# A change to a kernel

A Trainium2 kernel in raw Bass. Each change is traced through the code before it is run; then its result is given, and at the end why.

## The inputs

From the reference program:

~~~python
kernel_name = 'mk_perceiver_d1_seqx_r2_40a6de'
~~~

The reference program's inputs, by name, type and shape:

~~~text
x: float32 [4, 128, 512]
ctx_1024: float32 [4, 2048, 512]
L0_xattn_Wq: float32 [512, 512]
L0_xattn_bq: float32 [512]
L0_xattn_Wk: float32 [512, 512]
L0_xattn_bk: float32 [512]
L0_xattn_Wv: float32 [512, 512]
L0_xattn_bv: float32 [512]
L0_xattn_Wo: float32 [512, 512]
L0_xattn_bo: float32 [512]
L0_attn_Wq: float32 [512, 512]
L0_attn_Wk: float32 [512, 512]
L0_attn_Wv: float32 [512, 512]
L0_attn_Eq: float32 [129, 32]
L0_attn_Ek: float32 [129, 32]
L0_attn_Ev: float32 [129, 32]
L0_ffn_Wq: float32 [512, 512]
L0_ffn_bq: float32 [512]
L0_ffn_Wk: float32 [512, 512]
L0_ffn_bk: float32 [512]
L0_ffn_Wv: float32 [512, 512]
L0_ffn_bv: float32 [512]
L0_ffn_Wp: float32 [512, 512]
L0_ffn_bp: float32 [512]
L0_ffn_Wr: float32 [15, 512]
L0_ffn_br: float32 [15]
L0_ffn_Ws: float32 [2, 512]
L0_ffn_bs: float32 [2]
L0_ffn_temperature: float32 [16, 1, 1]
L0_ffn_query_embedding: float32 [16, 1, 32]
~~~

## The kernel

This version passes the check below. Parts that the changes do not touch are left out, as marked.

~~~python
from contextlib import ExitStack
import concourse.bass as bass
import numpy as np
from concourse import mybir
F32 = mybir.dt.float32
F32R = mybir.dt.float32r
BF16 = mybir.dt.bfloat16
ACT = mybir.ActivationFunctionType
ALU = mybir.AluOpType
AX = mybir.AxisListType
P = 128
B = 4
D = 512
C = D // P
H = 16
HD = D // H
J = P // HD
G = B * C
SK = 2048
T = SK // P
NR = 15
NG = NR + 2
EPS = 1e-5
SCALE = float(HD) ** -0.5
def program(nc, a, out):
    with ExitStack() as ctx:
        def sb(name, shape, dt=F32):
            return ctx.enter_context(nc.sbuf_tensor(name, shape, dt))
        def sem(name):
            return ctx.enter_context(nc.semaphore(name))
        x_res = sb("x_res", [P, B, D])
        with ExitStack() as first:
            q_blk = first.enter_context(nc.sbuf_tensor("q_blk", [P, G, 2 * P], F32))
            odd_hi = first.enter_context(nc.sbuf_tensor("odd_hi", [P, C, D], F32R))
            odd_lo = first.enter_context(nc.sbuf_tensor("odd_lo", [P, C, D], F32R))
# ... lines 36 to 38 left out
        x_hi = sb("x_hi", [P, C, D], F32R)
        x_lo = sb("x_lo", [P, C, D], F32R)
# ... lines 41 to 49 left out
        ident = sb("ident", [P, P])
# ... lines 51 to 58 left out
        stats = sb("stats", [P, B, 6])
        mean_var = sb("mean_var", [P, B, 2])
        rstd = sb("rstd", [P, B])
        temp = sb("temp", [P, H])
        soft = sb("soft", [P, 3, H])
# ... lines 64 to 68 left out
        b_gate = sb("b_gate", [P, NG])
        gate = sb("gate", [P, B, NG])
        gtmp = sb("gtmp", [P, B, 8])
        top8 = sb("top8", [P, B, 8])
        ps = ctx.enter_context(nc.psum_tensor("ps", [P, 8, 512], F32))
        def half(n, lo, hi):
            return s_buf[:, n, lo:hi, :].rearrange("p (c a) q -> p c (a q)", a=4)
        def as_bf16(t, n):
            return t.rearrange("p a q -> p (a q)").bitcast(BF16)[:, 0:n]
        LAG_S, LAG_AV, BURST = 2, 18, 4
        E = 1024
        pieces = s_buf[:, :, :, :].rearrange("p n (e a) q -> p n e (a q)", e=8)
        ctx_parts = ((x_hi, x_lo), (odd_hi, odd_lo))
        def v_of(t):
            return v_buf[:, t % 2]
        def k_step(t, i):
            return i if t == 0 else 8 * t - 4 + i
        def v_step(t, b):
            return min(8 * t + 8, 8 * T - 4) + b
        def dve_pieces(t):
            return 2 if t < T - 1 else 4
        def piece(t, p, n=1):
            return pieces[:, t % 2, p:p + n, :]
        y_ln0, y_ln = v_buf[:, 1], v_buf[:, 0]
        x_t0, wq_raw, wk_raw, wv_raw = (half(0, 16 * n, 16 * n + 16) for n in range(4))
# ... lines 94 to 104 left out
        SPLIT = 2
        def exp2_count(b):
            return H * min(b + 1, SPLIT) + max(b + 1 - SPLIT, 0)
        names = """x_in wq_in wk_in wv_in cols_in bv_in bo_in tab_in ctx_in ctx_hi ctx_lo wkv_hi wkv_lo wraw_in wsplit_hi wsplit_lo
            tab_steps x_hi_done x_lo_done rel_in small_in
            ident_done qmul_done qzero stats_done mv_done var_done std_done rstd_done ln_done tr_done q_psum qadd_done qblk_done xb_done
            pos_mul pos_done
            kv_psum kv_evac v_ready s_psum s_evac max_done m_steps m_psum m_sbuf sub_dve sub_pool exp_done
            sum_done z_steps r_sbuf r_psum attn_dve attn_pool av_done
# ... lines 114 to 126 left out
        WEIGHTS = [("Wo1", "kv_psum", 8 * T - 8), ("Wq2", "kv_psum", 8 * T), ("Wk2", "wo_psum", B), ("Wv2", "q2_psum", C),
                   ("Wq3", "k2_psum", C), ("Wk3", "v2_psum", B), ("Wv3", "q3_psum", B), ("Wp3", "k3_psum", C)]
        @block.sync
        def _(sp):
            def load(dst, src, name):
                sp.dma_start(dst, src).then_inc(s[name], 16)
            x_rows = a["x"].rearrange("b q e -> q b e")
            load(x_res[:], x_rows, "x_in")
            load(wq_raw, a["Wq1"], "wq_in")
            load(cols[:], a["cols"], "cols_in")
            load(wk_raw, a["Wk1"], "wk_in")
            load(raw[:], a["ctxT"][0], "ctx_in")
            load(tab_raw[:, 0, 0:2 * P - 1], a["EkTab"], "tab_in")
            load(tab_raw[:, 1, 0:2 * P - 1], a["EqTab"], "tab_in")
            load(wv_raw, a["Wv1"], "wv_in")
            load(bv_all, a["bv1"].partition_broadcast(P), "bv_in")
            load(eq_rel, a["EqRel"], "rel_in")
            load(ek_rel, a["EkRel"], "rel_in")
            load(bo_all, a["bo1"].partition_broadcast(P), "bo_in")
            def ctx_load(t):
                sp.wait_ge(s["ctx_hi"], C * t)
                sp.wait_ge(s["ctx_lo"], C * t)
                load(raw[:], a["ctxT"][t], "ctx_in")
            ctx_load(1)
            load(temp[:], a["temp"].partition_broadcast(P), "small_in")
            load(w_gate[:], a["Wg"], "small_in")
            load(b_gate[:], a["bg"].partition_broadcast(P), "small_in")
            for t in range(2, T):
                ctx_load(t)
            def weight_load(n):
                if n == 0:
                    sp.wait_ge(s["ctx_hi"], C * T)
                    sp.wait_ge(s["ctx_lo"], C * T)
                else:
                    sp.wait_ge(s["wsplit_lo"], n)
                load(raw[:], a[WEIGHTS[n][0]], "wraw_in")
            def pack(dst, parts, done, landed):
                sp.wait_ge(s[done], C)
                for r in range(3):
                    for j in range(J):
                        load(dst[r * HD:(r + 1) * HD, j * 2048:(j + 1) * 2048],
                             parts[j * HD:(j + 1) * HD, r].rearrange("p c n -> p (c n)"), landed)
            for n in range(4):
                weight_load(n)
            pack(q_pack, q_parts, "ql", "qpack_in")
            weight_load(4)
            pack(k_pack, k_parts, "kl", "kpack_in")
            weight_load(5)
            sp.wait_ge(s["rq_psum"], 16)
            load(ev_rel, a["EvRel"], "ev_in")
            weight_load(6)
            sp.wait_ge(s["ev2"], 4)
            load(bias3, a["bias3"].rearrange("(o n) e -> o n e", o=1).broadcast_to([P, 4, D]), "b3_in")
            weight_load(7)
            for b in range(B):
                sp.wait_ge(s["fin_done"], b + 1)
                sp.dma_start(out[b], x_res[:, b, :]).then_inc(s["out_done"], 16)
            sp.wait_ge(s["out_done"], 16 * B)
        @block.tensor
        def _(pe):
            mm = nc.tensor.matmul
            PARTS = ((0, 0), (0, 1), (1, 0))
            x_parts, w_parts = (x_hi, x_lo), (w_hi, w_lo)
            def transposes(y, banks, k):
                for c in range(C):
                    for b in range(B):
                        if c == 0:
                            pe.wait_ge(s["ln_done"], B * k + b + 1)
                        last = nc.tensor.transpose(ps[:, banks + c, b * P:(b + 1) * P], y[:, b, c * P:(c + 1) * P], ident[:])
                    last.then_inc(s["tr_done"], 1)
            def proj_t(slot, bank, done, hg, low_ready=None, x_parts=x_parts):
                for n, (u, v) in enumerate(PARTS):
                    if n == 2 and low_ready is not None:
                        pe.wait_ge(s["ctx_lo"], low_ready)
                    for c in range(C):
                        last = mm(ps[:, bank, :], w_parts[v][:, slot, c, hg * P:(hg + 1) * P], x_parts[u][:, c, :],
                                  start=n + c == 0, stop=n == 2 and c == C - 1)
                last.then_inc(done, 1)
            def proj_n(slot, bank, done, b, x_parts=x_parts):
                for n, (u, v) in enumerate(PARTS):
                    for c in range(C):
                        last = mm(ps[:, bank, :], x_parts[u][:, c, b * P:(b + 1) * P], w_parts[v][:, slot, c, :],
                                  start=n + c == 0, stop=n == 2 and c == C - 1)
                last.then_inc(done, 1)
            def out_proj(slot, bank, done, b):
                for n, (u, v) in enumerate(PARTS):
                    for c in range(C):
                        last = mm(ps[:, bank, :], x_parts[u][:, b, c * P:(c + 1) * P], w_parts[v][:, slot, c, :],
                                  start=n + c == 0, stop=n == 2 and c == C - 1)
                last.then_inc(done, 1)
            def weight_ready(n):
                pe.wait_ge(s["wsplit_lo"], n + 1)
            def project_k(t, i):
                if k_step(t, i) > 0:
                    pe.wait_ge(s["kv_evac"], k_step(t, i))
                if i == 0:
                    pe.wait_ge(s["ctx_hi"], C * t + C)
                if t == 0:
                    pe.wait_ge(s["wkv_lo"], 1)
                proj_t(0, 0, s["kv_psum"], i, low_ready=C * t + C if i == 0 else None, x_parts=ctx_parts[t % 2])
            def project_v(t, b):
                pe.wait_ge(s["kv_evac"], v_step(t, b))
                if t == 0:
                    pe.wait_ge(s["wkv_lo"], 2)
                proj_n(1, 0, s["kv_psum"], b, x_parts=ctx_parts[t % 2])
            def score(m):
                t, p = divmod(m, 8)
                c, b = divmod(p, 4)
                if m == 0:
                    pe.wait_ge(s["qblk_done"], 8)
                else:
                    pe.wait_ge(s["s_evac"], m)
# ... lines 239 to 246 left out
            def attend(n):
# ... lines 248 to 255 left out
                for i in range(2):
                    hg = 2 * c + i
                    for j in range(J):
                        h = hg * J + j
                        last = mm(ps[j * HD:(j + 1) * HD, 4 + b, hg * P:(hg + 1) * P],
                                  v_of(t)[:, b, h * HD:(h + 1) * HD], probs[:, j // 2, i, :, j % 2],
                                  start=t == 0 and hg == 0, stop=t == T - 1 and hg == C - 1, skip_group_check=True)
                last.then_inc(s["av_done"], 1)
            pe.wait_ge(s["ident_done"], 2)
            transposes(y_ln0, 4, 0)
            pe.wait_ge(s["wq_in"], 16)
            pe.wait_ge(s["x_hi_done"], C)
            for hg in range(C):
                for c in range(C):
                    last = mm(ps[:, 4 + hg, :], wq_raw[:, c, hg * P:(hg + 1) * P], x_t0[:, c, :],
                              start=c == 0, stop=c == C - 1)
                last.then_inc(s["q_psum"], 1)
            for n in range(8 * T + LAG_AV):
                t, i = divmod(n, 8)
# ... lines 275 to 283 left out
            weight_ready(0)
            for b in range(B):
                pe.wait_ge(s["x_lo_done"], b + 1)
                out_proj(0, b, s["wo_psum"], b)
            transposes(y_ln, 4, 1)
            weight_ready(1)
            pe.wait_ge(s["x_lo_done"], 2 * C)
            for hg in range(C):
                pe.wait_ge(s["x1_done"], hg + 1)
                proj_t(1, hg, s["q2_psum"], hg)
            weight_ready(2)
            for hg in range(C):
                proj_t(0, 4 + hg, s["k2_psum"], hg)
# ... lines 297 to 300 left out
            def relative(parts, pack, psum_done, drained):
                for n in range(16):
                    drained(n)
                    for i in range(8):
                        r = 8 * n + i
                        rows = pack[0:3 * HD, :].rearrange("p (n q) -> p n q", q=P)[:, :, r]
                        for u in range(3):
                            last = mm(ps[:, n % 8, i * 64:(i + 1) * 64], parts[:, u, P - 1 - r:2 * P - 1 - r], rows,
                                      start=u == 0, stop=u == 2, skip_group_check=True)
                    last.then_inc(psum_done, 1)
            def rk_free(n):
                if n < 4:
                    pe.wait_ge(s["v2_evac"], n + 1)
                elif n < 8:
                    pe.wait_ge(s["kf_evac"], n - 3)
                else:
                    pe.wait_ge(s["rk_evac"], n - 7)
            def rq_free(n):
                if n < 8:
                    pe.wait_ge(s["rk_evac"], 8 + n + 1)
                else:
                    pe.wait_ge(s["rq_evac"], n - 7)
# ... lines 323 to 328 left out
            def logits(b):
                for hg in range(C):
                    g = b * C + hg
                    if g < 4:
                        pe.wait_ge(s["rq_evac"], 8 + g + 1)
                    else:
                        pe.wait_ge(s["lg_done"], g - 3)
                    for j in range(J):
                        mm(ps[:, hg, j * P:(j + 1) * P], s_buf[:, 1, (j * C + hg) * B + b, :], ident[:],
                           start=j == 0, stop=False, is_transpose=True, skip_group_check=True)
                    mm(ps[:, hg, :], k_t[:, hg, b * P:(b + 1) * P], blocks[:, g].rearrange("p j m -> p (j m)"),
                       start=False, stop=True, skip_group_check=True).then_inc(s["lg_psum"], 1)
            def attention_t(b):
                pe.wait_ge(s["exp2"], exp2_count(b))
                for hg in range(C):
                    g = b * C + hg
                    if g < 4:
                        pe.wait_ge(s["rq_evac"], 12 + g + 1)
                    else:
                        pe.wait_ge(s["at_done"], g - 3)
                    for j in range(J):
                        last = nc.tensor.transpose(ps[:, 4 + hg, j * P:(j + 1) * P], lg[:, j * C + hg, b, :], ident[:])
                    last.then_inc(s["at_psum"], 1)
# ... lines 352 to 375 left out
                for hg in range(C):
                    last = nc.tensor.transpose(ps[:, b, hg * P:(hg + 1) * P], k_t[:, b, hg * P:(hg + 1) * P], ident[:])
                last.then_inc(s["back_psum"], 1)
            transposes(y_ln, 4, 2)
            pe.wait_ge(s["x_lo_done"], 3 * C)
            weight_ready(4)
            for b in range(B):
# ... lines 383 to 398 left out
            def logits3(b):
                bank = 4 * (b % 2)
                if b == 0:
                    pe.wait_ge(s["v3_done"], B)
                    pe.wait_ge(s["q3t_evac"], C)
                if b >= 2:
                    pe.wait_ge(s["sub3"], b - 1)
                for hg in range(C):
                    mm(ps[:, bank + hg, :], s_buf[:, 1, 32 + 4 * hg + b, :],
                       blocks[:, b * C + hg].rearrange("p j m -> p (j m)"), start=True, stop=True).then_inc(s["lg3_psum"], 1)
            def attention3_t(b):
                pe.wait_ge(s["exp3"], b + 1)
                if b < 2:
                    pe.wait_ge(s["sub3"], b + 3)
                else:
                    pe.wait_ge(s["at3_done"], C * (b - 1))
                for hg in range(C):
                    g = b * C + hg
                    for j in range(J):
                        last = nc.tensor.transpose(ps[:, 4 * (b % 2) + hg, j * P:(j + 1) * P], s_buf[:, 0, g * J + j, :],
                                                   ident[:])
                    last.then_inc(s["at3_psum"], 1)
# ... lines 421 to 449 left out
        @block.scalar
        def _(act):
            copy = nc.scalar.copy
            def ln_std(k):
                act.wait_ge(s["var_done"], k + 1)
                nc.scalar.activation(rstd[:], rstd[:], ACT.Sqrt).then_inc(s["std_done"], 1)
            def weight_hi(n):
                act.wait_ge(s["wraw_in"], 16 * (n + 1))
                act.wait_ge(s[WEIGHTS[n][1]], WEIGHTS[n][2])
                copy(w_hi[:, n % 2], raw[:]).then_inc(s["wsplit_hi"], 1)
            def ctx_split(t, b):
                if b == 0:
                    act.wait_ge(s["ctx_in"], 16 * t + 16)
                if t >= 2:
                    act.wait_ge(s["kv_psum"], v_step(t - 2, b) + 1)
                rows = slice(b * P, (b + 1) * P)
                copy(ctx_parts[t % 2][0][:, :, rows], raw[:, :, rows]).then_inc(s["ctx_hi"], 1)
            def k_copy(t, i):
                act.wait_ge(s["kv_psum"], k_step(t, i) + 1)
                if t > 0:
                    act.wait_ge(s["s_psum"], 8 * t - 4 if i < 2 else 8 * t)
                nc.scalar.activation(k_t[:, i, :], ps[:, 0, :], ACT.Identity,
                                     bias=cols[:, 1, i:i + 1]).then_inc(s["kv_evac"], 1)
            def v_copy(t, b):
                act.wait_ge(s["kv_psum"], v_step(t, b) + 1)
                if t >= 2:
                    act.wait_ge(s["av_done"], 8 * (t - 2) + 4 + b + 1)
                copy(v_of(t)[:, b, :], ps[:, 0, :]).then_inc(s["kv_evac"], 1)
            def s_copy(m):
                t, p = divmod(m, 8)
                act.wait_ge(s["s_psum"], m + 1)
                if m == 8:
                    act.wait_ge(s["pos_done"], 1)
                if t >= 2:
                    act.wait_ge(s["av_done"], m - 15)
                copy(piece(t, p).rearrange("p e (u n) -> p (e u) n", u=2), ps[:, 2:4, :]).then_inc(s["s_evac"], 1)
            def exp(k):
                t, p = divmod(k, 8)
                if p < 6:
                    act.wait_ge(s["sub_dve"], 3 * t + p // 2 + 1)
                else:
                    act.wait_ge(s["sub_pool"], t + 1)
                nc.scalar.activation(piece(t, p), piece(t, p), ACT.Exp).then_inc(s["exp_done"], 1)
            ln_std(0)
            for c in range(C):
                act.wait_ge(s["tr_done"], c + 1)
                copy(x_t0[:, c, :], ps[:, 4 + c, :]).then_inc(s["x_hi_done"], 1)
            act.wait_ge(s["wk_in"], 16)
            copy(w_hi[:, 0], wk_raw).then_inc(s["wkv_hi"], 1)
            for b in range(B):
                ctx_split(0, b)
            act.wait_ge(s["wv_in"], 16)
            copy(w_hi[:, 1], wv_raw).then_inc(s["wkv_hi"], 1)
            act.wait_ge(s["qadd_done"], 2)
            for hg in range(C):
                act.wait_ge(s["q_psum"], hg + 1)
                for v in range(2):
                    dst = q_blk[:, hg::C, :].rearrange("p b (q v) -> p b q v", v=2)[:, :, :, v]
                    nc.scalar.activation(dst, ps[:, 4 + hg, :].rearrange("p (b q) -> p b q", b=B), ACT.Identity,
                                         bias=q_add[:, v, hg:hg + 1], scale=q_mul[:, v:v + 1]).then_inc(s["qblk_done"], 1)
            act.wait_ge(s["cols_in"], 16)
            act.wait_ge(s["tab_steps"], 8)
            act.wait_ge(s["ln_done"], B)
            act.wait_ge(s["wkv_lo"], 2)
            FIRST_EXP = 2 * (LAG_S + 9) + 1
            def exp_in(slot):
                t, p = divmod(slot - FIRST_EXP, 16)
                if 0 <= t < T and p < 8:
                    exp(8 * t + p)
# ... lines 519 to 531 left out
                    s_copy(n - LAG_S)
                if n == 8 * T + LAG_S:
                    weight_hi(0)
            def split_hi(c, bank):
                copy(x_hi[:, c, :], ps[:, bank, :]).then_inc(s["x_hi_done"], 1)
            for b in range(B):
                act.wait_ge(s["av_done"], 8 * (T - 1) + 4 + b + 1)
                split_hi(b, 4 + b)
            weight_hi(1)
            act.wait_ge(s["soft_a"], 1)
            nc.scalar.activation(soft[:, 1], soft[:, 0], ACT.Exp).then_inc(s["soft_b"], 1)
            act.wait_ge(s["soft_b"], 1)
            nc.scalar.activation(soft[:, 2], soft[:, 1], ACT.Ln, bias=1.0).then_inc(s["soft_c"], 1)
            ln_std(1)
            for c in range(C):
                act.wait_ge(s["tr_done"], C + c + 1)
                split_hi(c, 4 + c)
            weight_hi(2)
            for hg in range(C):
                act.wait_ge(s["q2_psum"], hg + 1)
                copy(k_t[:, hg, :], ps[:, hg, :]).then_inc(s["q2_evac"], 1)
                act.wait_ge(s["q2_evac"], hg + 1)
                copy(q_parts[:, 0, hg, :], k_t[:, hg, :]).then_inc(s["qh"], 1)
            for hg in range(C):
                act.wait_ge(s["qr"], hg + 1)
                copy(q_parts[:, 1, hg, :], q_rest[:, hg, :]).then_inc(s["qm"], 1)
            weight_hi(3)
            kf = v_buf[:, 0]
            for hg in range(C):
                act.wait_ge(s["k2_psum"], hg + 1)
                copy(kf[:, hg, :], ps[:, 4 + hg, :]).then_inc(s["kf_evac"], 1)
                act.wait_ge(s["kf_evac"], hg + 1)
                copy(k_parts[:, 0, hg, :], kf[:, hg, :]).then_inc(s["kh"], 1)
# ... lines 565 to 576 left out
            def exp2(b):
                if b >= SPLIT:
                    act.wait_ge(s["sub2"], b - SPLIT + 1)
                    part = lg[:, :, b, :]
                    nc.scalar.activation(part, part, ACT.Exp, scale=SCALE).then_inc(s["exp2"], 1)
                    return
                act.wait_ge(s["neg2"], b + 1)
                for n in range(H):
                    part = lg[:, n, b, :]
                    key = slice(b * H + n, b * H + n + 1)
                    nc.scalar.activation(part, part, ACT.Exp, bias=neg_max[:, key], scale=SCALE,
                                         accum_out=rsum[:, key]).then_inc(s["exp2"], 1)
            def at_copy(b):
                for hg in range(C):
                    act.wait_ge(s["at_psum"], C * b + hg + 1)
                    copy(probs_t[:, C * b + hg, :, :], ps[:, 4 + hg, :]).then_inc(s["at_done"], 1)
# ... lines 593 to 601 left out
            for b in range(B):
                act.wait_ge(s["av2"], b + 1)
                copy(k_t[:, b, :], ps[:, b, :]).then_inc(s["ot2_evac"], 1)
            act.wait_ge(s["ev2"], 4)
            ev_part = ps[:, 4:8, :].rearrange("p a n -> p (a n)").rearrange("p (q g j) -> p g q j", g=G, j=J)
            for i in (2, 3):
                for j in range(J):
                    copy(ev_half[j * HD:(j + 1) * HD, :, :, i - 2],
                         ev_part[i * HD:(i + 1) * HD, :, :, j]).then_inc(s["ev_copied"], 1)
            ln_std(2)
            for c in range(C):
                act.wait_ge(s["tr_done"], 2 * C + c + 1)
                split_hi(c, 4 + c)
            weight_hi(6)
            act.wait_ge(s["q3_bias"], B)
            nc.scalar.activation(s_buf[:, 1, 16:32, :], s_buf[:, 1, 0:16, :], ACT.Square).then_inc(s["q3_sq"], 1)
            act.wait_ge(s["q3_ss"], 1)
            nc.scalar.activation(rsum[:], rsum[:], ACT.Sqrt).then_inc(s["q3_rt"], 1)
            for hg in range(C):
                act.wait_ge(s["k3_psum"], hg + 1)
                for j in range(J // 2, J):
                    rows = slice(j * HD, (j + 1) * HD)
                    nc.scalar.activation(blocks[rows, hg::C, j, :], ps[rows, 4 + hg, :].rearrange("p (b q) -> p b q", b=B),
                                         ACT.Identity, bias=cols[rows, 2, hg:hg + 1]).then_inc(s["k3_blocks_act"], 1)
            weight_hi(7)
            act.wait_ge(s["q3t_psum"], 1)
            for c in range(C):
                copy(s_buf[:, 1, 32 + 4 * c:36 + 4 * c, :], ps[:, 4 + c, :]).then_inc(s["q3t_evac"], 1)
            def exp3(b):
                act.wait_ge(s["sub3"], b + 1)
                part = s_buf[:, 0, b * H:(b + 1) * H, :]
                nc.scalar.activation(part, part, ACT.Exp, scale=SCALE).then_inc(s["exp3"], 1)
            def at3_copy(b):
                for hg in range(C):
                    act.wait_ge(s["at3_psum"], C * b + hg + 1)
                    copy(probs_t[:, C * b + hg, :, :], ps[:, 4 * (b % 2) + hg, :]).then_inc(s["at3_done"], 1)
# ... lines 638 to 654 left out
        def _(pool):
# ... lines 656 to 671 left out
            def v_bias(t, b):
                pool.wait_ge(s["kv_evac"], v_step(t, b) + 1)
                v = v_of(t)[:, b, :]
                pool.tensor_tensor(v, v, bv_all, ALU.add).then_inc(s["v_ready"], 1)
            def ctx_split(t, b):
                pool.wait_ge(s["ctx_hi"], B * t + b + 1)
                rows = slice(b * P, (b + 1) * P)
                hi, lo = ctx_parts[t % 2]
                pool.tensor_tensor(lo[:, :, rows], raw[:, :, rows], hi[:, :, rows],
                                   ALU.subtract).then_inc(s["ctx_lo"], 1)
            def weight_lo(n):
                pool.wait_ge(s["wsplit_hi"], n + 1)
                pool.tensor_tensor(w_lo[:, n % 2], raw[:], w_hi[:, n % 2], ALU.subtract).then_inc(s["wsplit_lo"], 1)
            def spread(t, n):
                return t[:, :].rearrange("p (o q u) -> p o q u", o=1, u=1).broadcast_to([P, n, P, 2])
            def pairs(t, p, n):
                return piece(t, p, n).rearrange("p e (u q v) -> p (e u) q v", q=P, v=2)
            def subtract(t):
                pool.wait_ge(s["m_sbuf"], t + 1)
                part = pairs(t, 6, 2)
                pool.tensor_tensor(part, part, spread(m_all, 8), ALU.subtract).then_inc(s["sub_pool"], 1)
            def normalise(t):
                pool.wait_ge(s["r_sbuf"], t + 1)
                for p in range(dve_pieces(t), 8):
                    part = pairs(t, p, 1)
                    pool.tensor_tensor(part, part, spread(r_all, 4), ALU.mult).then_inc(s["attn_pool"], 1)
            def between(t):
                for b in range(B):
                    if t + 2 < T:
                        ctx_split(t + 2, b)
                    v_bias(t, b)
            for b in range(B):
                ctx_split(1, b)
            for t in range(T):
# ... lines 706 to 709 left out
                normalise(t)
            pool.wait_ge(s["ln_done"], B)
            pool.wait_ge(s["bo_in"], 16)
            bo = bo_all.rearrange("p (o e) -> p o e", o=1).broadcast_to([P, B, D])
            pool.tensor_tensor(x_res[:], x_res[:], bo, ALU.add).then_inc(s["xb_done"], 1)
            pool.wait_ge(s["s_psum"], 8 * T)
            pool.wait_ge(s["kv_psum"], 8 * T)
            pool.memset(blocks[:], 0.0).then_inc(s["qzero"], 1)
            for n in range(1, 6):
                weight_lo(n)
            pool.wait_ge(s["ln_done"], 3 * B)
            pool.wait_ge(s["b3_in"], 16)
            bp = bias3[:, 3:4, :].broadcast_to([P, B, D])
            pool.tensor_tensor(x_res[:], x_res[:], bp, ALU.add).then_inc(s["xp_done"], 1)
            pool.wait_ge(s["soft_d"], 1)
            qe = bias3[:, 1, :].rearrange("p (h d) -> p h d", h=H)
            pool.tensor_tensor(qe, qe, soft[:, 0, :].rearrange("p (h o) -> p h o", o=1).broadcast_to([P, H, HD]),
                               ALU.mult).then_inc(s["qe_done"], 1)
            weight_lo(6)
            weight_lo(7)
        @block.vector
        def _(dve):
            tt = nc.vector.tensor_tensor
            def layer_norm(k, ready):
                for b in range(B):
                    ready(b)
                    nc.vector.bn_stats(stats[:, b, :], x_res[:, b, :]).then_inc(s["stats_done"], 1)
                for b in range(B):
                    dve.wait_ge(s["stats_done"], B * k + b + 1)
                    nc.vector.bn_aggr(mean_var[:, b, :], stats[:, b, :]).then_inc(s["mv_done"], 1)
                dve.wait_ge(s["mv_done"], B * (k + 1))
                nc.vector.tensor_scalar(rstd[:], mean_var[:, :, 1], EPS, None, ALU.add).then_inc(s["var_done"], 1)
                dve.wait_ge(s["std_done"], k + 1)
                nc.vector.reciprocal(rstd[:], rstd[:]).then_inc(s["rstd_done"], 1)
                dve.wait_ge(s["rstd_done"], k + 1)
                for b in range(B):
                    y = y_ln0 if k == 0 else y_ln
                    nc.vector.tensor_scalar(y[:, b, :], x_res[:, b, :], mean_var[:, b, 0:1], rstd[:, b:b + 1],
                                            ALU.subtract, ALU.mult).then_inc(s["ln_done"], 1)
            for j in range(J):
                rows = slice(j * HD, (j + 1) * HD)
                nc.vector.memset(q_mul[rows, j % 2:j % 2 + 1], SCALE).then_inc(s["qmul_done"], 1)
                nc.vector.memset(q_mul[rows, 1 - j % 2:2 - j % 2], 0.0).then_inc(s["qmul_done"], 1)
            dve.wait_ge(s["x_in"], 16)
            layer_norm(0, lambda b: None)
            dve.wait_ge(s["cols_in"], 16)
            dve.wait_ge(s["qmul_done"], 8)
            for v in range(2):
                nc.vector.tensor_scalar(q_add[:, v, :], cols[:, 0, :], q_mul[:, v:v + 1], None,
                                        ALU.mult).then_inc(s["qadd_done"], 1)
            dve.wait_ge(s["wkv_hi"], 1)
            tt(w_lo[:, 0], wk_raw, w_hi[:, 0], ALU.subtract).then_inc(s["wkv_lo"], 1)
            for b in range(B):
                dve.wait_ge(s["ctx_hi"], b + 1)
                rows = slice(b * P, (b + 1) * P)
                tt(x_lo[:, :, rows], raw[:, :, rows], x_hi[:, :, rows], ALU.subtract).then_inc(s["ctx_lo"], 1)
            dve.wait_ge(s["wkv_hi"], 2)
            tt(w_lo[:, 1], wv_raw, w_hi[:, 1], ALU.subtract).then_inc(s["wkv_lo"], 1)
            dve.wait_ge(s["rel_in"], 32)
            tt(eq_rel, eq_rel, ek_rel, ALU.mult).then_inc(s["pos_mul"], 1)
            dve.wait_ge(s["pos_mul"], 1)
            nc.vector.tensor_reduce(pos[:], eq_rel, AX.X, ALU.add).then_inc(s["pos_done"], 1)
# ... lines 772 to 777 left out
            def pairs(t, p, n):
                return piece(t, p, n).rearrange("p e (u q v) -> p (e u) q v", q=P, v=2)
            def over_pairs(t, p, n):
                return piece(t, p, n).rearrange("p e (u q v) -> p q (e u) v", q=P, v=2)
            def maximum(t, k):
                dve.wait_ge(s["s_evac"], 8 * t + 2 * k + 2)
                if k == 0 and t > 0:
                    dve.wait_ge(s["sub_dve"], 3 * t)
                nc.vector.tensor_reduce(m_ps if k == 0 else m_next[:, k % 2, :], over_pairs(t, 2 * k, 2), AX.XY,
                                        ALU.max).then_inc(s["max_done"], 1)
            def early_maximum(t, k):
                dve.wait_ge(s["max_done"], 4 * t + k + 1)
                if k == 2:
                    dve.wait_ge(s["m_steps"], 2 * t + 1)
                tt(m_ps, m_ps, m_next[:, k % 2, :], ALU.max).then_inc(s["m_steps"], 1)
            def late_maximum(t):
                dve.wait_ge(s["max_done"], 4 * t + 4)
                dve.wait_ge(s["m_steps"], 2 * t + 2)
                if t > 0:
                    dve.wait_ge(s["sub_pool"], t)
                tt(m_all[:], m_ps, m_next[:, 1, :], ALU.max).then_inc(s["m_sbuf"], 1)
                tt(m_ps, m_ps, m_next[:, 1, :], ALU.max).then_inc(s["m_psum"], 1)
            def subtract(t):
                dve.wait_ge(s["m_psum"], t + 1)
                for u in range(3):
                    part = pairs(t, 2 * u, 2)
                    tt(part, part, m_wide.broadcast_to([P, 8, P, 2]), ALU.subtract).then_inc(s["sub_dve"], 1)
            def total(t, k):
                p, n = ((0, 4), (4, 2), (6, 2))[k]
                dve.wait_ge(s["exp_done"], 8 * t + p + n)
                if k == 0 and t > 0:
                    dve.wait_ge(s["attn_dve"], t)
                nc.vector.tensor_reduce(r_ps if k == 0 else z_next[:, k % 2, :], over_pairs(t, p, n), AX.XY,
                                        ALU.add).then_inc(s["sum_done"], 1)
# ... lines 812 to 824 left out
            def normalise(t):
                dve.wait_ge(s["r_psum"], t + 1)
                for u in range(dve_pieces(t) // 2):
                    part = pairs(t, 2 * u, 2)
                    tt(part, part, r_wide.broadcast_to([P, 8, P, 2]), ALU.mult).then_inc(s["attn_dve"], 1)
# ... lines 830 to 848 left out
                if more:
                    maximum(t + 1, 2)
                    early_maximum(t + 1, 2)
            def split_lo(c, bank, n):
                dve.wait_ge(s["x_hi_done"], C * n + c + 1)
                tt(x_lo[:, c, :], ps[:, bank, :], x_hi[:, c, :], ALU.subtract).then_inc(s["x_lo_done"], 1)
            for b in range(B):
                split_lo(b, 4 + b, 1)
            dve.wait_ge(s["xb_done"], 1)
            def residual1(b):
                dve.wait_ge(s["wo_psum"], b + 1)
                tt(x_res[:, b, :], ps[:, b, :], x_res[:, b, :], ALU.add).then_inc(s["x1_done"], 1)
                dve.wait_ge(s["x1_done"], b + 1)
            layer_norm(1, residual1)
            dve.wait_ge(s["soft_c"], 1)
            nc.vector.scalar_tensor_tensor(soft[:, 0], temp[:], 0.0, soft[:, 2], ALU.max, ALU.add).then_inc(s["soft_d"], 1)
            for c in range(C):
                split_lo(c, 4 + c, 2)
            for hg in range(C):
                dve.wait_ge(s["qh"], hg + 1)
                tt(q_rest[:, hg, :], k_t[:, hg, :], q_parts[:, 0, hg, :], ALU.subtract).then_inc(s["qr"], 1)
            for hg in range(C):
                dve.wait_ge(s["qm"], hg + 1)
                tt(q_parts[:, 2, hg, :], q_rest[:, hg, :], q_parts[:, 1, hg, :], ALU.subtract).then_inc(s["ql"], 1)
            dve.wait_ge(s["qzero"], 1)
            kf = v_buf[:, 0]
            for hg in range(C):
# ... lines 876 to 894 left out
            def keys(t, b):
                return t[:, b * H:(b + 1) * H].rearrange("p (h o) -> p h o", o=1).broadcast_to([P, H, P])
# ... lines 897 to 921 left out
            for i in range(2):
                for j in range(J):
                    dst = out_t[j * HD:(j + 1) * HD, :, :, i]
                    tt(dst, ev_part[i * HD:(i + 1) * HD, :, :, j], dst, ALU.add).then_inc(s["ot2_done"], 1)
            dve.wait_ge(s["ev_copied"], 8)
            dst = out_t[:, :, :, 2:4]
            tt(dst, ev_half, dst, ALU.add).then_inc(s["ot2_done"], 1)
            dve.wait_ge(s["rinv2"], 1)
            for b in range(B):
                dve.wait_ge(s["back_psum"], b + 1)
                r = rinv[:, b * H:(b + 1) * H].rearrange("p (j c o) -> p c j o", j=J, o=1).broadcast_to([P, C, J, HD])
                tt(v_buf[:, 0, b, :].rearrange("p (c j d) -> p c j d", c=C, j=J),
                   ps[:, b, :].rearrange("p (c j d) -> p c j d", c=C, j=J), r, ALU.mult).then_inc(s["back_mul"], 1)
            def residual2(b):
                dve.wait_ge(s["back_mul"], b + 1)
                tt(x_res[:, b, :], x_res[:, b, :], v_buf[:, 0, b, :], ALU.add).then_inc(s["x2_done"], 1)
                dve.wait_ge(s["x2_done"], b + 1)
            layer_norm(2, residual2)
            for c in range(C):
                split_lo(c, 4 + c, 3)
            dve.wait_ge(s["b3_in"], 16)
            q3 = s_buf[:, 1, 0:16, :].rearrange("p (b a) n -> p b (a n)", b=B)
            q3h = s_buf[:, 1, 0:16, :].rearrange("p a n -> p (a n)").rearrange("p (n d) -> p n d", d=HD)
            sq = s_buf[:, 1, 16:32, :].rearrange("p a n -> p (a n)").rearrange("p (n d) -> p n d", d=HD)
            for b in range(B):
                dve.wait_ge(s["q3_psum"], b + 1)
                tt(q3[:, b, :], ps[:, b, :], bias3[:, 0, :], ALU.add).then_inc(s["q3_bias"], 1)
            dve.wait_ge(s["q3_sq"], 1)
            nc.vector.tensor_reduce(rsum[:], sq, AX.X, ALU.add).then_inc(s["q3_ss"], 1)
            dve.wait_ge(s["q3_rt"], 1)
            nc.vector.reciprocal(rinv[:], rsum[:]).then_inc(s["q3_rn"], 1)
            dve.wait_ge(s["q3_rn"], 1)
            r = rinv[:, :].rearrange("p (b h) -> p b h", b=B)
            tt(r, r, soft[:, 0:1, :].broadcast_to([P, B, H]), ALU.mult).then_inc(s["q3_rsp"], 1)
            for hg in range(C):
                dve.wait_ge(s["k3_psum"], hg + 1)
# ... lines 958 to 1035 left out
def kernel(**inputs):
# ... lines 1037 to 1039 left out
    def chunks(w):
        return w.reshape(C, P, -1).transpose(1, 0, 2)
    rel = np.clip(np.arange(P)[:, None] - np.arange(P)[None, :], -64, 64) + 64
    span = np.arange(2 * P - 1)
    arrays = {
# ... lines 1045 to 1052 left out
        "EkTab": np.tile(f["L0_attn_Ek"][np.clip(127 - span, -64, 64) + 64].T, (3, 1)),
        "EqTab": np.tile(f["L0_attn_Eq"][np.clip(span - 127, -64, 64) + 64].T, (3, 1)),
# ... lines 1055 to 1063 left out
    aps = {k: nc.dram_tensor("in_" + k, v.shape, mybir.dt.from_np(v.dtype), kind="ExternalInput").ap()
           for k, v in arrays.items()}
    out = nc.dram_tensor("out", (B, P, D), F32, kind="ExternalOutput").ap()
# ... lines 1067 to 1070 left out
~~~

## The check

Each version is built for the chip and then run in the instruction-level simulator with its race detector on. The run must end, and the outputs must be finite and agree with the reference within bounds. A version can fail by a data race, a semaphore race, a deadlock, NaN or inf, wrong values, a read of memory that it has not written, or a refusal by the build. The simulator fills memory that was never written with NaN and refuses most reads of bytes that still belong to an earlier tile.

## Change 1, to the kernel above

~~~diff
--- before.py
+++ after.py
@@ -69,6 +69,7 @@
         b_gate = sb("b_gate", [P, NG])
         gate = sb("gate", [P, B, NG])
         gtmp = sb("gtmp", [P, B, 8])
+        eps = gtmp[:, 0, 7:8]
         top8 = sb("top8", [P, B, 8])
         ps = ctx.enter_context(nc.psum_tensor("ps", [P, 8, 512], F32))
         def half(n, lo, hi):
@@ -107,7 +108,7 @@
             return H * min(b + 1, SPLIT) + max(b + 1 - SPLIT, 0)
         names = """x_in wq_in wk_in wv_in cols_in bv_in bo_in tab_in ctx_in ctx_hi ctx_lo wkv_hi wkv_lo wraw_in wsplit_hi wsplit_lo
             tab_steps x_hi_done x_lo_done rel_in small_in
-            ident_done qmul_done qzero stats_done mv_done var_done std_done rstd_done ln_done tr_done q_psum qadd_done qblk_done xb_done
+            ident_done qmul_done qzero stats_done mv_done eps_done std_done rstd_done ln_done tr_done q_psum qadd_done qblk_done xb_done
             pos_mul pos_done
             kv_psum kv_evac v_ready s_psum s_evac max_done m_steps m_psum m_sbuf sub_dve sub_pool exp_done
             sum_done z_steps r_sbuf r_psum attn_dve attn_pool av_done
@@ -187,17 +188,15 @@
             mm = nc.tensor.matmul
             PARTS = ((0, 0), (0, 1), (1, 0))
             x_parts, w_parts = (x_hi, x_lo), (w_hi, w_lo)
-            def transposes(y, banks, k):
+            def transposes(y, k, b):
+                pe.wait_ge(s["ln_done"], B * k + b + 1)
                 for c in range(C):
-                    for b in range(B):
-                        if c == 0:
-                            pe.wait_ge(s["ln_done"], B * k + b + 1)
-                        last = nc.tensor.transpose(ps[:, banks + c, b * P:(b + 1) * P], y[:, b, c * P:(c + 1) * P], ident[:])
-                    last.then_inc(s["tr_done"], 1)
+                    last = nc.tensor.transpose(ps[:, 4 + b, c * P:(c + 1) * P], y[:, b, c * P:(c + 1) * P], ident[:])
+                last.then_inc(s["tr_done"], 1)
             def proj_t(slot, bank, done, hg, low_ready=None, x_parts=x_parts):
                 for n, (u, v) in enumerate(PARTS):
                     if n == 2 and low_ready is not None:
-                        pe.wait_ge(s["ctx_lo"], low_ready)
+                        pe.wait_ge(s[low_ready[0]], low_ready[1])
                     for c in range(C):
                         last = mm(ps[:, bank, :], w_parts[v][:, slot, c, hg * P:(hg + 1) * P], x_parts[u][:, c, :],
                                   start=n + c == 0, stop=n == 2 and c == C - 1)
@@ -208,7 +207,7 @@
                         last = mm(ps[:, bank, :], x_parts[u][:, c, b * P:(b + 1) * P], w_parts[v][:, slot, c, :],
                                   start=n + c == 0, stop=n == 2 and c == C - 1)
                 last.then_inc(done, 1)
-            def out_proj(slot, bank, done, b):
+            def out_proj(slot, bank, done, b, x_parts=x_parts):
                 for n, (u, v) in enumerate(PARTS):
                     for c in range(C):
                         last = mm(ps[:, bank, :], x_parts[u][:, b, c * P:(c + 1) * P], w_parts[v][:, slot, c, :],
@@ -223,7 +222,7 @@
                     pe.wait_ge(s["ctx_hi"], C * t + C)
                 if t == 0:
                     pe.wait_ge(s["wkv_lo"], 1)
-                proj_t(0, 0, s["kv_psum"], i, low_ready=C * t + C if i == 0 else None, x_parts=ctx_parts[t % 2])
+                proj_t(0, 0, s["kv_psum"], i, low_ready=("ctx_lo", C * t + C) if i == 0 else None, x_parts=ctx_parts[t % 2])
             def project_v(t, b):
                 pe.wait_ge(s["kv_evac"], v_step(t, b))
                 if t == 0:
@@ -262,7 +261,8 @@
                                   start=t == 0 and hg == 0, stop=t == T - 1 and hg == C - 1, skip_group_check=True)
                 last.then_inc(s["av_done"], 1)
             pe.wait_ge(s["ident_done"], 2)
-            transposes(y_ln0, 4, 0)
+            for b in range(B):
+                transposes(y_ln0, 0, b)
             pe.wait_ge(s["wq_in"], 16)
             pe.wait_ge(s["x_hi_done"], C)
             for hg in range(C):
@@ -284,13 +284,16 @@
             weight_ready(0)
             for b in range(B):
                 pe.wait_ge(s["x_lo_done"], b + 1)
-                out_proj(0, b, s["wo_psum"], b)
-            transposes(y_ln, 4, 1)
+                out_proj(0, b, s["wo_psum"], b, x_parts=ctx_parts[1])
+                if b >= 2:
+                    transposes(y_ln, 1, b - 2)
+            for b in range(2, B):
+                transposes(y_ln, 1, b)
             weight_ready(1)
-            pe.wait_ge(s["x_lo_done"], 2 * C)
+            pe.wait_ge(s["x_hi_done"], 3 * C)
             for hg in range(C):
                 pe.wait_ge(s["x1_done"], hg + 1)
-                proj_t(1, hg, s["q2_psum"], hg)
+                proj_t(1, hg, s["q2_psum"], hg, low_ready=("x_lo_done", 2 * C))
             weight_ready(2)
             for hg in range(C):
                 proj_t(0, 4 + hg, s["k2_psum"], hg)
@@ -376,7 +379,8 @@
                 for hg in range(C):
                     last = nc.tensor.transpose(ps[:, b, hg * P:(hg + 1) * P], k_t[:, b, hg * P:(hg + 1) * P], ident[:])
                 last.then_inc(s["back_psum"], 1)
-            transposes(y_ln, 4, 2)
+            for b in range(B):
+                transposes(y_ln, 2, b)
             pe.wait_ge(s["x_lo_done"], 3 * C)
             weight_ready(4)
             for b in range(B):
@@ -450,9 +454,9 @@
         @block.scalar
         def _(act):
             copy = nc.scalar.copy
-            def ln_std(k):
-                act.wait_ge(s["var_done"], k + 1)
-                nc.scalar.activation(rstd[:], rstd[:], ACT.Sqrt).then_inc(s["std_done"], 1)
+            def ln_std(k, b):
+                act.wait_ge(s["mv_done"], B * k + b + 1)
+                nc.scalar.activation(rstd[:, b:b + 1], mean_var[:, b, 1:2], ACT.Sqrt, bias=eps).then_inc(s["std_done"], 1)
             def weight_hi(n):
                 act.wait_ge(s["wraw_in"], 16 * (n + 1))
                 act.wait_ge(s[WEIGHTS[n][1]], WEIGHTS[n][2])
@@ -490,10 +494,13 @@
                 else:
                     act.wait_ge(s["sub_pool"], t + 1)
                 nc.scalar.activation(piece(t, p), piece(t, p), ACT.Exp).then_inc(s["exp_done"], 1)
-            ln_std(0)
-            for c in range(C):
-                act.wait_ge(s["tr_done"], c + 1)
-                copy(x_t0[:, c, :], ps[:, 4 + c, :]).then_inc(s["x_hi_done"], 1)
+            act.wait_ge(s["eps_done"], 1)
+            for b in range(B):
+                ln_std(0, b)
+            for b in range(B):
+                act.wait_ge(s["tr_done"], b + 1)
+                copy(x_t0[:, :, b * P:(b + 1) * P],
+                     ps[:, 4 + b, :].rearrange("p (c q) -> p c q", c=C)).then_inc(s["x_hi_done"], 1)
             act.wait_ge(s["wk_in"], 16)
             copy(w_hi[:, 0], wk_raw).then_inc(s["wkv_hi"], 1)
             for b in range(B):
@@ -532,20 +539,27 @@
                     s_copy(n - LAG_S)
                 if n == 8 * T + LAG_S:
                     weight_hi(0)
-            def split_hi(c, bank):
-                copy(x_hi[:, c, :], ps[:, bank, :]).then_inc(s["x_hi_done"], 1)
-            for b in range(B):
-                act.wait_ge(s["av_done"], 8 * (T - 1) + 4 + b + 1)
-                split_hi(b, 4 + b)
-            weight_hi(1)
+            def split_hi(k, b):
+                act.wait_ge(s["tr_done"], B * k + b + 1)
+                if k == 1:
+                    act.wait_ge(s["kv_psum"], 8 * T)
+                copy(x_hi[:, :, b * P:(b + 1) * P],
+                     ps[:, 4 + b, :].rearrange("p (c q) -> p c q", c=C)).then_inc(s["x_hi_done"], 1)
             act.wait_ge(s["soft_a"], 1)
             nc.scalar.activation(soft[:, 1], soft[:, 0], ACT.Exp).then_inc(s["soft_b"], 1)
             act.wait_ge(s["soft_b"], 1)
             nc.scalar.activation(soft[:, 2], soft[:, 1], ACT.Ln, bias=1.0).then_inc(s["soft_c"], 1)
-            ln_std(1)
-            for c in range(C):
-                act.wait_ge(s["tr_done"], C + c + 1)
-                split_hi(c, 4 + c)
+            nc.scalar.activation(soft[:, 1], soft[:, 2], ACT.Sqrt)
+            for b in range(B):
+                act.wait_ge(s["av_done"], 8 * (T - 1) + 4 + b + 1)
+                copy(odd_hi[:, b, :], ps[:, 4 + b, :]).then_inc(s["x_hi_done"], 1)
+            weight_hi(1)
+            for b in range(B):
+                ln_std(1, b)
+                if b >= 2:
+                    split_hi(1, b - 2)
+            for b in range(B - 2, B):
+                split_hi(1, b)
             weight_hi(2)
             for hg in range(C):
                 act.wait_ge(s["q2_psum"], hg + 1)
@@ -608,10 +622,12 @@
                 for j in range(J):
                     copy(ev_half[j * HD:(j + 1) * HD, :, :, i - 2],
                          ev_part[i * HD:(i + 1) * HD, :, :, j]).then_inc(s["ev_copied"], 1)
-            ln_std(2)
-            for c in range(C):
-                act.wait_ge(s["tr_done"], 2 * C + c + 1)
-                split_hi(c, 4 + c)
+            for b in range(B):
+                ln_std(2, b)
+                if b >= 2:
+                    split_hi(2, b - 2)
+            for b in range(B - 2, B):
+                split_hi(2, b)
             weight_hi(6)
             act.wait_ge(s["q3_bias"], B)
             nc.scalar.activation(s_buf[:, 1, 16:32, :], s_buf[:, 1, 0:16, :], ACT.Square).then_inc(s["q3_sq"], 1)
@@ -713,7 +729,7 @@
             bo = bo_all.rearrange("p (o e) -> p o e", o=1).broadcast_to([P, B, D])
             pool.tensor_tensor(x_res[:], x_res[:], bo, ALU.add).then_inc(s["xb_done"], 1)
             pool.wait_ge(s["s_psum"], 8 * T)
-            pool.wait_ge(s["kv_psum"], 8 * T)
+            pool.wait_ge(s["wo_psum"], B)
             pool.memset(blocks[:], 0.0).then_inc(s["qzero"], 1)
             for n in range(1, 6):
                 weight_lo(n)
@@ -730,28 +746,33 @@
         @block.vector
         def _(dve):
             tt = nc.vector.tensor_tensor
-            def layer_norm(k, ready):
-                for b in range(B):
-                    ready(b)
-                    nc.vector.bn_stats(stats[:, b, :], x_res[:, b, :]).then_inc(s["stats_done"], 1)
-                for b in range(B):
-                    dve.wait_ge(s["stats_done"], B * k + b + 1)
-                    nc.vector.bn_aggr(mean_var[:, b, :], stats[:, b, :]).then_inc(s["mv_done"], 1)
-                dve.wait_ge(s["mv_done"], B * (k + 1))
-                nc.vector.tensor_scalar(rstd[:], mean_var[:, :, 1], EPS, None, ALU.add).then_inc(s["var_done"], 1)
-                dve.wait_ge(s["std_done"], k + 1)
-                nc.vector.reciprocal(rstd[:], rstd[:]).then_inc(s["rstd_done"], 1)
-                dve.wait_ge(s["rstd_done"], k + 1)
-                for b in range(B):
-                    y = y_ln0 if k == 0 else y_ln
-                    nc.vector.tensor_scalar(y[:, b, :], x_res[:, b, :], mean_var[:, b, 0:1], rstd[:, b:b + 1],
-                                            ALU.subtract, ALU.mult).then_inc(s["ln_done"], 1)
+            def moments(k, b):
+                nc.vector.bn_stats(stats[:, b, :], x_res[:, b, :]).then_inc(s["stats_done"], 1)
+                dve.wait_ge(s["stats_done"], B * k + b + 1)
+                nc.vector.bn_aggr(mean_var[:, b, :], stats[:, b, :]).then_inc(s["mv_done"], 1)
+            def normalised(k, b):
+                y = y_ln0 if k == 0 else y_ln
+                dve.wait_ge(s["std_done"], B * k + b + 1)
+                nc.vector.reciprocal(rstd[:, b:b + 1], rstd[:, b:b + 1]).then_inc(s["rstd_done"], 1)
+                dve.wait_ge(s["rstd_done"], B * k + b + 1)
+                nc.vector.tensor_scalar(y[:, b, :], x_res[:, b, :], mean_var[:, b, 0:1], rstd[:, b:b + 1],
+                                        ALU.subtract, ALU.mult).then_inc(s["ln_done"], 1)
+            def split_lo(k, b):
+                dve.wait_ge(s["x_hi_done"], B * (k + 1) + b + 1)
+                cols_b = slice(b * P, (b + 1) * P)
+                tt(x_lo[:, :, cols_b], ps[:, 4 + b, :].rearrange("p (c q) -> p c q", c=C), x_hi[:, :, cols_b],
+                   ALU.subtract).then_inc(s["x_lo_done"], 1)
             for j in range(J):
                 rows = slice(j * HD, (j + 1) * HD)
                 nc.vector.memset(q_mul[rows, j % 2:j % 2 + 1], SCALE).then_inc(s["qmul_done"], 1)
                 nc.vector.memset(q_mul[rows, 1 - j % 2:2 - j % 2], 0.0).then_inc(s["qmul_done"], 1)
             dve.wait_ge(s["x_in"], 16)
-            layer_norm(0, lambda b: None)
+            nc.vector.memset(eps, EPS).then_inc(s["eps_done"], 1)
+            for b in range(B):
+                moments(0, b)
+                if b >= 1:
+                    normalised(0, b - 1)
+            normalised(0, B - 1)
             dve.wait_ge(s["cols_in"], 16)
             dve.wait_ge(s["qmul_done"], 8)
             for v in range(2):
@@ -849,21 +870,26 @@
                 if more:
                     maximum(t + 1, 2)
                     early_maximum(t + 1, 2)
-            def split_lo(c, bank, n):
-                dve.wait_ge(s["x_hi_done"], C * n + c + 1)
-                tt(x_lo[:, c, :], ps[:, bank, :], x_hi[:, c, :], ALU.subtract).then_inc(s["x_lo_done"], 1)
-            for b in range(B):
-                split_lo(b, 4 + b, 1)
+            for b in range(B):
+                dve.wait_ge(s["x_hi_done"], C + b + 1)
+                tt(odd_lo[:, b, :], ps[:, 4 + b, :], odd_hi[:, b, :], ALU.subtract).then_inc(s["x_lo_done"], 1)
             dve.wait_ge(s["xb_done"], 1)
             def residual1(b):
                 dve.wait_ge(s["wo_psum"], b + 1)
                 tt(x_res[:, b, :], ps[:, b, :], x_res[:, b, :], ALU.add).then_inc(s["x1_done"], 1)
                 dve.wait_ge(s["x1_done"], b + 1)
-            layer_norm(1, residual1)
+            for b in range(B):
+                residual1(b)
+                moments(1, b)
+                if b >= 1:
+                    normalised(1, b - 1)
+                if b >= 2:
+                    split_lo(1, b - 2)
+            normalised(1, B - 1)
+            for b in range(B - 2, B):
+                split_lo(1, b)
             dve.wait_ge(s["soft_c"], 1)
             nc.vector.scalar_tensor_tensor(soft[:, 0], temp[:], 0.0, soft[:, 2], ALU.max, ALU.add).then_inc(s["soft_d"], 1)
-            for c in range(C):
-                split_lo(c, 4 + c, 2)
             for hg in range(C):
                 dve.wait_ge(s["qh"], hg + 1)
                 tt(q_rest[:, hg, :], k_t[:, hg, :], q_parts[:, 0, hg, :], ALU.subtract).then_inc(s["qr"], 1)
@@ -936,9 +962,16 @@
                 dve.wait_ge(s["back_mul"], b + 1)
                 tt(x_res[:, b, :], x_res[:, b, :], v_buf[:, 0, b, :], ALU.add).then_inc(s["x2_done"], 1)
                 dve.wait_ge(s["x2_done"], b + 1)
-            layer_norm(2, residual2)
-            for c in range(C):
-                split_lo(c, 4 + c, 3)
+            for b in range(B):
+                residual2(b)
+                moments(2, b)
+                if b >= 1:
+                    normalised(2, b - 1)
+                if b >= 2:
+                    split_lo(2, b - 2)
+            normalised(2, B - 1)
+            for b in range(B - 2, B):
+                split_lo(2, b)
             dve.wait_ge(s["b3_in"], 16)
             q3 = s_buf[:, 1, 0:16, :].rearrange("p (b a) n -> p b (a n)", b=B)
             q3h = s_buf[:, 1, 0:16, :].rearrange("p a n -> p (a n)").rearrange("p (n d) -> p n d", d=HD)
~~~

### Trace

1. The hunks in order:
- `eps = gtmp[:, 0, 7:8]`: a new name for one column of `gtmp`.
- Names: `var_done` becomes `eps_done`.
- PE `transposes(y, k, b)`: one call per batch into bank 4+b; `tr_done` counts batches.
- `proj_t`: `low_ready` is a (name, count) pair; `out_proj` takes `x_parts`; `project_k` passes the pair.
- PE first norm: loop over b.
- PE out-projection: reads `ctx_parts[1]` (`odd_hi`, `odd_lo`), interleaved with transposes; q2 waits `x_hi_done` 3C, then `x_lo_done` 2C inside.
- PE third norm: loop over b.
- ACT `ln_std(k, b)`: Sqrt of `mean_var[:, b, 1:2]` with `bias=eps`.
- ACT first norm: `eps_done`, four Sqrts, copies from bank 4+b.
- ACT middle: `split_hi(k, b)`, softplus chain moved ahead, a new Sqrt `soft[:, 2]` to `soft[:, 1]`, attention output into `odd_hi`, interleaved norm.
- ACT third norm: interleaved.
- Pool: `blocks` memset waits `wo_psum` B instead of `kv_psum` 8T.
- DVE: `moments`, `normalised`, `split_lo(k, b)`, `eps` memset, three interleaved norms, `odd_lo` split.

2. Who writes `eps` before it is read? DVE runs `nc.vector.memset(eps, EPS).then_inc(s["eps_done"], 1)` ahead of `moments(0, 0)`, and ACT runs `act.wait_ge(s["eps_done"], 1)` ahead of `ln_std(0, 0)`. A [P, 1] bias is legal for an activation. Later users of `gtmp` sit in left-out lines, so nothing is claimed about them.

3. Do the norm counts agree? `mv_done` reaches B*k+b+1: 1..4, 5..8, 9..12, matched by `ln_std`. `std_done` rises once per Sqrt, and `normalised` waits B*k+b+1. `rstd_done` is 1..12 likewise. `mean_var` read by `normalised` comes from `bn_aggr` on the same DVE, but `std_done` arrives only after ACT met `mv_done`, so that read is ordered through ACT. Writing `rstd[:, b]` by ACT for k=1 comes after ACT's earlier wait on `ln_done` B; for k=2 ACT has waited on `tr_done` 8, which follows `ln_done` 8.

4. First norm on PE and ACT. Batch 0 writes bank 4 in four column blocks, `tr_done` 1; batch 3 writes bank 7, `tr_done` 4. ACT views bank 4+b as `p c q` and fills `x_t0[:, :, b*P:(b+1)*P]`, the same layout as before. PE waits `x_hi_done` C before q overwrites banks 4..7. The layout and banks hold.

5. Does the interleaved second norm deadlock? PE issues out_proj 0, 1, 2 on `x_lo_done` 1..3, then `transposes(y_ln, 1, 0)` on `ln_done` 5. DVE at b=1 runs `normalised(1, 0)` on `std_done` 5, which ACT gives once `mv_done` is 5 and `weight_hi(1)` is past. `weight_hi(1)` needs `wraw_in` 32, which needs `wsplit_lo` 1; pool's printed loop begins at `range(1, 6)`, so the zeroth low part precedes the memset that now waits `wo_psum` 4. No cycle there. Middle trip, DVE b=2: `wo_psum` 3, `mv_done` 7, then `split_lo(1, 0)` waits `x_hi_done` 9; ACT at b=2 has met `mv_done` 7 and waits `tr_done` 5, which PE gives after out_proj 2. Last trip: `split_lo(1, 3)` waits `x_hi_done` 12, from `split_hi(1, 3)` on `tr_done` 8, from `ln_done` 8. It drains.

6. Moved softplus: could `soft_a` now come too late? Its increment is in left-out lines. On DVE it must precede the printed `dve.wait_ge(s["soft_c"], 1)`, and the printed lines from the last `maximum` to that wait hold none, so on DVE it comes before the loop. The pool lines printed after its main loop hold none either. No cycle shows.

7. `odd_hi` and `odd_lo` reuse. The last readers are the projections of t=15; ACT's copies wait `av_done` 125..128 and ACT has already met `kv_psum` through `v_copy`. `q_blk` is 16 KiB and the two odd tensors 8 KiB each, in the `first` stack that ends early; the memset now waits `wo_psum` B, after the last out_proj read of them. DVE's reads precede `x_lo_done`, which PE met. Ordered.

8. PSUM in the second norm. Transposes of batch 0 overwrite bank 4 after PE met `x_lo_done` 3, so both the ACT copy and the DVE subtract of bank 4 are done. Batch 1 goes to bank 5 after `x_lo_done` 4. k2 writes bank 4+hg after `x_lo_done` 8. q2 writes bank hg after `x1_done` hg+1. No bank is shared.

9. Now the added ACT instruction and its neighbours:
`nc.scalar.activation(soft[:, 2], soft[:, 1], ACT.Ln, bias=1.0).then_inc(s["soft_c"], 1)`
`nc.scalar.activation(soft[:, 1], soft[:, 2], ACT.Sqrt)`
The second reads the [P, 16] that the first writes. Is there a wait between them? ACT has no `act.wait_ge(s["soft_c"], 1)`; the only waiter on `soft_c` is DVE. Does queue order alone close it? The Trainium skill's Vector engine page says the pipeline drain does not make a same-engine read-after-write safe, measured also for a ScalarE accumulator output used as the next op's scale; back-to-back ACTIVATEs overlap by about 93 ns according to its ScalarE page. Strict FIFO issue is therefore not completion.

10. Does the kernel itself treat this hazard as real on ACT? The pair just above has `act.wait_ge(s["soft_b"], 1)` between Exp and Ln, and `act.wait_ge(s["q2_evac"], hg + 1)` stands between two ACT copies through `k_t`. The new Sqrt is the only printed dependent pair left bare. Its output is not read again in printed lines, so values are unaffected, but the read of `soft[:, 2]` is unordered with its write on every schedule.

11. Third norm, briefly. `transposes(y_ln, 2, b)` overwrites banks 4..7 after `ln_done` 9+b, behind `std_done` from ACT after its `ev_part` copies; DVE also waited `ev_copied` 8. `y_ln` in `v_buf[:, 0]` is rewritten for b-1 after `residual2(b-1)` read it and `x2_done` was met. `x_lo_done` 9..12 fits 3C on PE, and `x_hi_done` 13..16 fits the waits of DVE in `split_lo(2, b)`.

12. Weighing: counts, banks and the reuse of the odd tensors close. The one fault followed to its end is the unsynchronised Sqrt on `soft[:, 2]`, present in the instruction stream on every schedule. The values would remain finite and right, so the race detector is expected to report first.

Verdict before the run: it fails with a data race (chance of passing: 8 in 100).

### Result

The version failed with a data race.

~~~text
RaceCondition: Single-core race (core 0)
READ(soft) without proper synchronization with prior op WRITE(soft) which is Activation instruction #469, but this READ is only synchronized with Activation instructions through #468.
Prior Instruction I-7035 : ACT Activation wait:S[soft_b]>=1 out=[dt.float32@soft_set+32:[[48, 128], [1, 16]]] in=[dt.float32@soft_set+16:[[48, 128], [1, 16]], 1, 1, 0] func=ActivationFunctionType.Ln  update:S[soft_c]++1
Current Instruction I-7036 : ACT Activation out=[dt.float32@soft_set+16:[[48, 128], [1, 16]]] in=[dt.float32@soft_set+32:[[48, 128], [1, 16]], 0, 1, 0] func=ActivationFunctionType.Sqrt 
~~~

## Trying a fix

Step 9 found this: the WRITE is the Ln into `soft[:, 2]`, Activation #469 (I-7035), and the READ is the added Sqrt (I-7036), synchronized only through #468, the count `soft_b` supplies. A repair is to make ACT wait for `soft_c` before the Sqrt.

~~~diff
--- before.py
+++ after.py
@@ -550,4 +550,5 @@
             act.wait_ge(s["soft_b"], 1)
             nc.scalar.activation(soft[:, 2], soft[:, 1], ACT.Ln, bias=1.0).then_inc(s["soft_c"], 1)
+            act.wait_ge(s["soft_c"], 1)
             nc.scalar.activation(soft[:, 1], soft[:, 2], ACT.Sqrt)
             for b in range(B):
~~~

The wait is met only when the Ln has completed, so it orders both the Sqrt's read of `soft[:, 2]` and its write of `soft[:, 1]`, which the Ln read. `soft_c` rises once, by the Ln ahead of the wait, so no cycle is added and the wait of DVE is unaffected. The remaining risk is a later fault that this one hid, in the reuse of `odd_hi`, `odd_lo` or `gtmp` by left-out lines; the printed counts close. Chance of passing: 86 in 100.

The patched version passed the check.

The run confirms that the wait on `soft_c` closes the reported pair and that no later fault appears in the check; nothing was run on a chip. It cures the fault: the added wait orders a real dependence and keeps all of change 1. No other printed ACT pair needs the same mending. The forecast's worry about left-out uses of `odd_hi`, `odd_lo` and `gtmp` did not show.

## Why change 1 failed

The deciding rule is that a read needs a wait or an explicit drain between it and the write, even on one engine; the message shows it for this pair, and the Trainium skill's Vector engine page supports it with a measured stale ScalarE accumulator output.

Before the change no printed ACT line read `soft[:, 2]`; the printed reader, on DVE, waits for `soft_c`.

On a chip a stale read would spoil only the Sqrt's own output, and no printed line reads `soft[:, 1]` afterwards.

The trace in hindsight. Step 9 decided it, by asking whether any ACT wait stands between the Ln and the Sqrt. Step 10 confirmed it against the waited pairs on `soft_b` and `q2_evac`. Recounted: `av_done` 125 to 128, `x_hi_done` 9 to 12 and 13 to 16, `x_lo_done` 8 and 12, `q_blk` 16 KiB with each odd tensor 8 KiB.

Step 6 rested on left-out lines for `soft_a`. Step 5 inferred the zeroth `weight_lo` from `range(1, 6)`, and step 7 relied on `v_copy` calls that are left out. The patched version keeps all of these lines and passes, so the run bears out, for the simulator, that no deadlock or race follows there; it does not show the left-out lines themselves.

To carry over. When an instruction is added that reads what an earlier instruction on the same engine writes, look for an explicit drain of that engine between the two, or for a wait on that engine, ahead of the read, that is met only once the writer has completed, even if the added result is never used. The wait may be on the writer's own semaphore, or on one that another engine raises after it has waited for the writer.
